# A change to a kernel

A Trainium2 kernel in raw Bass. Each change is traced through the code before it is run; then its result is given, and at the end why.

## The inputs

The reference program's inputs, by name, type and shape:

~~~text
L0_attn_x: float32 [4, 512, 128]
L0_attn_W_in: float32 [576, 128]
L0_attn_dw_weight: float32 [256, 4]
L0_attn_dw_bias: float32 [256]
L0_attn_W_bc: float32 [4096, 256]
L0_attn_W_out: float32 [128, 256]
L0_attn_skip: float32 [256]
L0_attn_A_log: float32 [32, 32]
L0_attn_dt_bias: float32 [32]
L0_ffn_w1_w: float32 [512, 128]
L0_ffn_w1_s: float32 [512]
L0_ffn_w2_w: float32 [512, 128]
L0_ffn_w2_s: float32 [512]
L0_ffn_h1_w: float32 [512, 512]
L0_ffn_h1_s: float32 [512]
L0_ffn_h2_w: float32 [512, 512]
L0_ffn_h2_s: float32 [512]
L0_ffn_w3_w: float32 [128, 512]
L0_ffn_w3_s: float32 [128]
L1_attn_norm_w: float32 [128]
L1_attn_Wq: float32 [128, 1024]
L1_attn_Wkv: float32 [128, 2048]
L1_attn_Wout: float32 [1024, 128]
L1_attn_Wg: float32 [128, 16]
L1_ffn_w1_w: float32 [512, 128]
L1_ffn_w1_s: float32 [512]
L1_ffn_w2_w: float32 [512, 128]
L1_ffn_w2_s: float32 [512]
L1_ffn_h1_w: float32 [512, 512]
L1_ffn_h1_s: float32 [512]
L1_ffn_h2_w: float32 [512, 512]
L1_ffn_h2_s: float32 [512]
L1_ffn_w3_w: float32 [128, 512]
L1_ffn_w3_s: float32 [128]
~~~

## The kernel

This version passes the check below. Parts that the changes do not touch are left out, as marked.

~~~python
from contextlib import ExitStack
import concourse.bass as bass
from concourse import mybir
F32 = mybir.dt.float32
ACT = mybir.ActivationFunctionType
ALU = mybir.AluOpType
AX = mybir.AxisListType
P = 128
B, T, D = 4, 512, 128
TOK = B * T
TILES = TOK // P
TPB = T // P
DI, H, N, KC = 256, 32, 32, 4
DH = DI // H
G4 = 4
HG = H // G4
# ... lines 17 to 27 left out
HEADS, DHEAD = 16, 64
# ... lines 29 to 32 left out
class Kernel:
    def __init__(self, nc, ctx, debug):
# ... lines 35 to 39 left out
        self.ident = ctx.enter_context(nc.sbuf_tensor("ident", [P, P], F32))
        self.ffn_loaded = [nc.alloc_semaphore(f"ffn_loaded{n}") for n in range(2)]
        self.att_loaded = nc.alloc_semaphore("att_loaded")
def tools(nc, ctx):
# ... lines 44 to 49 left out
    def sb(name, *shape):
        return ctx.enter_context(nc.sbuf_tensor(name, list(shape), F32))
# ... lines 52 to 58 left out
def front(k, m, ins, scratch):
    nc = k.nc
    with ExitStack() as ctx:
# ... lines 62 to 103 left out
        after = xp[:].rearrange("p b t -> p (b t)")
# ... lines 105 to 134 left out
        def _(sp):
# ... lines 136 to 154 left out
            for n in range(2):
                f, j = split(MADE[-n])[1:]
# ... lines 157 to 188 left out
        def _(dve):
# ... lines 190 to 192 left out
            for hf in range(2):
                ts = slice(hf * half, (hf + 1) * half)
# ... lines 195 to 202 left out
                dve.tensor_scalar(std[:, ts], mv[:, ts, 1], LN_EPS, None, ALU.add).then_inc(s["vare"], 1)
            for hf in range(2):
                ts = slice(hf * half, (hf + 1) * half)
                dve.wait_ge(s["std"], hf + 1)
                dve.reciprocal(rstd[:, ts], std[:, ts]).then_inc(s["rstd"], 1)
# ... lines 208 to 287 left out
        def _(pe):
# ... lines 289 to 292 left out
            def turn_rows(b):
                for t in range(b * TPB, (b + 1) * TPB):
                    pe.wait_ge(s["xn"], t + 1)
                    pe.transpose(k.bank[b][:, t % TPB * P:(t % TPB + 1) * P], xn[:, t, :],
                                 k.ident[:]).then_inc(s["xnT_ready"], 1)
# ... lines 298 to 317 left out
            for n in range(3):
                pe.wait_ge(s["ab"], 2 * n + 2)
                for h in range(G4):
                    mm = pe.transpose(ABB[n][:, h * P:(h + 1) * P], ab[:, n, h].rearrange("p g t -> p (g t)"), k.ident[:])
# ... lines 322 to 339 left out
            for g in range(TILES // 2):
# ... lines 341 to 344 left out
                for q in range(4):
                    t, c = 2 * g + q // 2, q % 2
                    mm = pe.transpose(BGB[g % 2][:, q * P:(q + 1) * P], m["valueT"][:, c, t * P:(t + 1) * P], k.ident[:])
                mm.then_inc(s["uT_ready"], 1)
            pe.wait_ge(s["pf"], 2)
            for g in range(B):
                if g >= 2:
                    pe.wait_ge(s["pfT_taken"], g - 1)
                for q in range(TPB):
                    mm = pe.transpose(PFB[g % 2][0:PCOL, q * P:(q + 1) * P], pf[:, g * TPB + q, :], k.ident[:])
# ... lines 355 to 359 left out
            def prepare(e):
                t, f, j = split(MADE[e])
# ... lines 362 to 405 left out
        def _(act):
            act.preload_act_table_set("sqrt_and_others")
            for hf in range(2):
                act.wait_ge(s["vare"], hf + 1)
                ts = slice(hf * TILES // 2, (hf + 1) * TILES // 2)
                act.activation(std[:, ts], std[:, ts], ACT.Sqrt).then_inc(s["std"], 1)
# ... lines 412 to 416 left out
            for g in range(B):
                act.wait_ge(s["xnT_ready"], TPB * (g + 1))
                act.copy(xp[:, g, PAD:], k.bank[g][:]).then_inc(s["xnT_taken"], 1)
# ... lines 420 to 441 left out
            act.copy(feL[:], ABB[2][:].rearrange("p (h t) -> p h t", t=P)[:, :, P - 1]).then_inc(s["abT_taken"], 1)
# ... lines 443 to 452 left out
            def u(g):
                act.wait_ge(s["uT_ready"], g + 1)
                act.copy(m["u"][:, 2 * g:2 * g + 2].rearrange("p t c -> p (t c)"), BGB[g % 2][:]).then_inc(s["u"], 1)
            def pft(g):
                act.wait_ge(s["pfT_ready"], g + 1)
                act.copy(pfT[:, g * T:(g + 1) * T], PFB[g % 2][0:PCOL, :]).then_inc(s["pfT_taken"], 1)
# ... lines 459 to 472 left out
            def keep(e):
# ... lines 474 to 477 left out
                act.copy(pre[:, r], BGB[e % 2][:]).then_inc(s["pre_taken"], 1)
# ... lines 479 to 491 left out
            for f in range(2):
                act.mul(m["own"][:, f], k.ident[:], skip[:, f:f + 1]).then_inc(s["own"], 1)
# ... lines 494 to 510 left out
            for n in range(LINKS // 2):
                act.wait_ge(s["ent_ready"], n + 1)
                act.copy(m["ent"][:, 2 * n:2 * n + 2].rearrange("p t f c -> p (t f c)"), k.bank[n % 4][:]).then_inc(s["ent"], 1)
        @block.gpsimd
        def _(pool):
            pool.memset(k.ident[:], 0.0).then_inc(s["tri_set"], 1)
            pool.memset(ones_le[:], 1.0).then_inc(s["tri_set"], 1)
            pool.memset(ones_lt[:], 1.0).then_inc(s["tri_set"], 1)
            pool.wait_ge(s["tri_set"], 3)
            pool.affine_select(out=k.ident[:], in_=k.ident[:], compare_op=ALU.not_equal, fill=1.0, base=0,
                               pattern=[[-1, P]], channel_multiplier=1).then_inc(s["consts"], 1)
            pool.affine_select(out=ones_le[:], in_=ones_le[:], compare_op=ALU.is_ge, fill=0.0, base=0,
                               pattern=[[1, P]], channel_multiplier=-1).then_inc(s["consts"], 1)
            pool.affine_select(out=ones_lt[:], in_=ones_lt[:], compare_op=ALU.is_ge, fill=0.0, base=-1,
                               pattern=[[1, P]], channel_multiplier=-1).then_inc(s["consts"], 1)
            pool.memset(xp[:, :, 0:PAD], 0.0).then_inc(s["consts"], 1)
            pool.wait_ge(s["consts"], 4)
            for f in range(2):
                own = k.ident[0:PCOL, 0:PCOL].rearrange("p (z f i j) -> p z f j i", z=2, f=2, i=G4)[:, :, f]
                pool.tensor_tensor(emask[:, f * 16:(f + 1) * 16].rearrange("p (j i) -> p j i", i=G4), own[:, 0], own[:, 1],
                                   ALU.add).then_inc(s["em"], 1)
            pool.wait_ge(s["em"], 3)
            pool.wait_ge(s["aexp"], 2)
            pool.wait_ge(s["xn"], TILES)
            pool.tensor_tensor(AB[:], alog[:].unsqueeze(1).broadcast_to([PCOL, H, N]),
                               emask[:].unsqueeze(2).broadcast_to([PCOL, H, N]), ALU.mult).then_inc(s["AB"], 1)
            pool.wait_ge(s["AB"], 1)
            pool.wait_ge(s["w_loaded"], 16)
            pool.wait_ge(s["small_loaded"], 48)
            for tap in range(KC):
                pool.tensor_tensor(wk[:, tap], w_in[:, DI + PCOL:], dwb[:, :, tap], ALU.mult).then_inc(s["wk"], 1)
            def alpha(i):
                for q in range(STEPS):
                    if i >= 2:
                        j = STEPS * (i - 2) + q + 1
                        wait_alone(pool, s["rec"], 4 * j + 2 - j % 2, s["Wset"])
                    col = abL[:, :, i * STEPS + q]
                    pool.tensor_tensor(C[:, i % 2, q].rearrange("p (h n) -> p h n", n=N),
                                       col.unsqueeze(2).broadcast_to([P, G4, N]),
                                       A[:].rearrange("p (h n) -> p h n", n=N), ALU.mult).then_inc(s["alpha"], 1)
            pool.wait_ge(s["abT_taken"], 1)
            alpha(0)
            alpha(1)
            def factor(c, f):
                return m["W"][:, :, 4 * f:4 * f + 4, c * G4:(c + 1) * G4]
            def by_head(flat, f):
                return flat.rearrange("p (t f i j) -> p f t j i", t=TILES, f=2, i=G4)[:, f]
            def per_token(flat):
                return flat.rearrange("p (t h) -> p t h", h=H)
            pool.wait_ge(s["exF"], 4)
            pool.wait_ge(s["rdt"], 1)
            pool.wait_ge(s["dt"], 1)
            pool.tensor_tensor(pf[:, :, 0:H], per_token(dt), per_token(dt), ALU.mult).then_inc(s["pf"], 1)
            pool.wait_ge(s["fm"], 1)
            pool.tensor_scalar(pf[:, :, H:PCOL], per_token(fm), 1.0, 1.0, ALU.add, ALU.mult).then_inc(s["pf"], 1)
            alpha(2)
            for f in range(2):
                pool.tensor_tensor(factor(0, f), by_head(rdt, f), by_head(exi, f), ALU.mult).then_inc(s["factors"], 1)
                pool.tensor_copy(factor(1, f), by_head(rdt, f)).then_inc(s["factors"], 1)
            alpha(3)
            for f in range(2):
                pool.memset(factor(2, f), 1.0).then_inc(s["factors"], 1)
                pool.tensor_copy(factor(3, f), by_head(ex[:, 1], f)).then_inc(s["factors"], 1)
            for i in range(4, NBLK):
                alpha(i)
            pool.wait_ge(s["gate_ready"], 2 * B)
            for f in range(2):
                lanes = k.ident[:].rearrange("p (f j t) -> p f t j", f=2, j=4)[:, f]
                pool.tensor_copy(pick[:, f].rearrange("p t (j d) -> p t j d", j=4),
                                 lanes.unsqueeze(3).broadcast_to([P, TILES, 4, DH])).then_inc(s["pick"], 1)
def split(q):
    t, r = divmod(q, HG)
    return t, r // 4, r % 4
def project_unit(pe, m, q, bank):
    t, f, j = split(q)
    for c in range(2):
        w = m["w_bc"][:, c].rearrange("p (f i j c n) -> p f j c i n", f=2, i=4, j=4, c=4)[:, f, j]
        mm = pe.matmul(bank, m["valueT"][:, c, t * P:(t + 1) * P], w, start=(c == 0), stop=(c == 1))
    return mm
def mix(k, m, ins, scratch, weights):
    nc = k.nc
    EARLY = TILES - TPB
    UNITS = TILES * HG
    PAIRS = UNITS // 2
# ... lines 595 to 600 stand in the diff
        rec = sb("rec", P, RL, 2, 8, HN)
        dd = sb("dd", P, RL, 2, HN)
        sq = m["sq"]
        ss = sb("ss", P, 2, 2, 4 * G4)
        nr = sb("nr", P, 2, 2, 4 * G4)
        rn = sb("rn", P, 2, 2, 4 * G4)
        pp = sb("pp", P, 2, 8, HN)
        ct = sb("ct", P, RC, G4, 2 * N)
        bp = sb("bp", P, RB, 3, 2, G4, 2 * N)
        qk = sb("qk", P, RQ, 2, 2, P)
        uz = sb("uz", P, 2, 2, 4 * DIAG)
        hz = sb("hz", P, 2, 4 * DIAG)
        hT = sb("hT", P, 2, 2, 2 * N)
        gs = sb("gs", P, 2, 2 * N)
        tk = sb("tk", P, 2, 2, 2 * N)
        ygc = sb("ygc", P, 2, 2 * N + P)
        oc = sb("oc", P, D)
        yg = sb("yg", P, 2, 2, P)
        nmean = sb("mx_nmean", P, EARLY)
        var = sb("mx_var", P, EARLY)
        std = sb("mx_std", P, EARLY)
        rstd = sb("mx_rstd", P, EARLY)
        eps = sb("mx_eps", P, 1)
        junk = sb("mx_junk", P, D)
        rows = m["gateT"][:, 0].rearrange("p (t d) -> p t d", d=D)
        s = {n: sem("mx_" + n) for n in (
            "bcp", "eps", "mean", "var", "std", "rstd", "row",
            "o_loaded", "bc", "sq", "ss", "root", "rn", "scaled", "prod", "bt", "ca", "ct", "tp", "qk", "s",
            "pm", "masked", "uz", "hz_clear", "yg", "gs", "tk", "hT", "turned", "hz", "yg_done", "out", "oc", "x", "ygc",
            )}
        loaded = [sem(f"mx_tl{r}") for r in range(RL)]
        first = [sem(f"mx_first{u}") for u in range(2)]
        dd_loaded = [sem(f"mx_dd{r}") for r in range(RL)]
        back = sb("back", P, 2, 4 * HN)
        back_loaded = [sem(f"mx_back{r}") for r in range(2)]
        def projected(q):
            return q - sum(e < q for e in PREPARED)
        def fetched(q):
            return sum(e < q for e in PREPARED)
        TP, SE, SO, YG = k.bank[0], k.bank[1], k.bank[2], k.bank[3]
        block = ctx.enter_context(nc.Block())
        def carried(t):
            return t % TPB != 0
        def passes_on(t):
            return t % TPB != TPB - 1
        def links(t, f):
            return 2 * LINKED.index(t) + f
        psi = scratch["psi"].rearrange("(g c) t f -> c t g f", g=HG)
        span = scratch["psi"].rearrange("(g c) t f -> c g (t f)", g=HG)[:, :, 2 * HN:2 * HN + P * REC].rearrange(
            "c g (t f) -> c t g f", f=REC)
        det = scratch["det"].rearrange("c t (g f) -> c t g f", g=HG)
        @block.sync
        def _(sp):
            for n in range(PAIRS):
                t, r = n // 4, n % RL
                g = slice(2 * (n % 4), 2 * (n % 4) + 2)
                if n == RL - 1:
                    sp.dma_start(w_out[:], ins["w_out"].rearrange("(c p) d -> p c d", p=P)).then_inc(s["o_loaded"], 16)
                if n >= RL:
                    sp.wait_ge(s["prod"], 2 * (n - RL) + 2)
                    sp.wait_ge(s["ct"], 2 * (n - RL) + 2)
                if n == 0:
                    for u in range(2):
                        sp.dma_start(rec[:, 0, u, 0:4].rearrange("p c n -> p (c n)"), span[0, :, u]).then_inc(first[u], 16)
                        sp.dma_start(rec[:, 0, u, 4:8].rearrange("p c n -> p (c n)"), psi[0, 1:P + 1, u]).then_inc(first[u], 16)
                else:
                    sp.dma_start(rec[:, r, :, 0:4].rearrange("p g c n -> p g (c n)"), span[t, :, g]).then_inc(loaded[r], 16)
                    sp.dma_start(rec[:, r, :, 4:8].rearrange("p g c n -> p g (c n)"), psi[t, 1:P + 1, g]).then_inc(loaded[r], 16)
                sp.dma_start(dd[:, r], det[t, :, g]).then_inc(dd_loaded[r], 16)
                if 2 * n + 5 in PREPARED:
                    e = PREPARED.index(2 * n + 5)
                    if e >= 2:
                        sp.wait_ge(s["bcp"], e - 1)
                    sp.dma_start(back[:, e % 2], scratch["bcs"][e]).then_inc(back_loaded[e % 2], 16)
            sp.wait_ge(s["bc"], projected(UNITS))
            load_ffn(sp, m, weights, k.ffn_loaded[0])
            sp.wait_ge(k.ffn_loaded[0], FFN_LOADS)
        @block.tensor
        def _(pe):
            def project(q):
                if q in PREPARED:
                    return
                if q >= 4:
                    pe.wait_ge(s["prod"], q - 3)
                project_unit(pe, m, q, k.bank[4 + q % 4][:]).then_inc(s["bc"], 1)
            def turn_both(q):
                pe.wait_ge(s["ct"], q + 1)
# ... lines 688 to 699 stand in the diff
                for pair in range(2):
                    mm = pe.transpose(TP[:, (2 + pair) * P:(3 + pair) * P], bp[:, q // 2 % RB, 0, q % 2, 2 * pair:2 * pair + 2].rearrange("p l n -> p (l n)"),
                                      k.ident[:])
                mm.then_inc(s["tp"], 1)
            def scores(q):
                pe.wait_ge(s["qk"], q + 1)
                if q >= 2:
                    pe.wait_ge(s["pm"], q // 2 * 2)
                for pair in range(2):
                    for l in range(2):
                        lane = slice(64 * l, 64 * l + 64)
                        mm = pe.matmul((SE, SO)[l][:, (q % 2 * 2 + pair) * P:(q % 2 * 2 + pair + 1) * P], qk[lane, q % RQ, 1, pair],
                                       qk[lane, q % RQ, 0, pair])
                mm.then_inc(s["s"], 1)
            def outputs(q):
                t, f, j = split(q)
                pe.wait_ge(s["masked"], q // 2 + 1)
                if j == 0:
# ... lines 718 to 725 stand in the diff
                                   start=(j == 0), stop=(j == 3 and not carried(t)))
                if carried(t):
                    for i in range(4):
                        row = slice(32 * i, 32 * i + 32)
                        mm = pe.matmul(YG[row, 2 * N:2 * N + P], hz[:, f, P * j + 32 * i:P * j + 32 * i + 32], qk[:, q % RQ, 0, i // 2],
                                       start=False, stop=(j == 3))
                if j == 1:
                    for i in range(4):
                        row = slice(32 * i, 32 * i + 32)
                        mm = pe.matmul(YG[row, 2 * N:2 * N + P], m["own"][:, f, row], m["valueT"][:, f, t * P:(t + 1) * P],
                                       start=False, stop=False)
# ... lines 737 to 757 stand in the diff
                    if 2 <= p + LEAD < PAIRS:
# ... lines 759 to 772 stand in the diff
            def square(g):
                q = 2 * g + 1
                if q in PREPARED:
                    e = PREPARED.index(q)
                    act.wait_ge(back_loaded[e % 2], 16 * (e // 2 + 1))
                    act.wait_ge(s["prod"], q - 3)
                    act.copy(k.bank[4 + q % 4][:], back[:, e % 2]).then_inc(s["bcp"], 1)
                    act.wait_ge(s["bcp"], e + 1)
                act.wait_ge(s["bc"], projected(2 * g + 2))
                if g >= 1:
                    act.wait_ge(s["ss"], g)
                act.activation(sq[:], k.banks[:, 4 + 2 * (g % 2):6 + 2 * (g % 2)], ACT.Square).then_inc(s["sq"], 1)
            def root(g):
                act.wait_ge(s["ss"], g + 1)
                if g >= 2:
                    act.wait_ge(s["rn"], 2 * (g - 2) + 1)
                act.activation(nr[:, g % 2], ss[:, g % 2], ACT.Sqrt).then_inc(s["root"], 1)
            def copy_qk(q):
                act.wait_ge(s["tp"], q + 1)
                if q >= RQ:
                    act.wait_ge(s["yg"], q - RQ + 1)
                act.copy(qk[:, q % RQ].rearrange("p a b t -> p (a b t)"), TP[:]).then_inc(s["qk"], 1)
            def copy_scores(p):
                act.wait_ge(s["s"], 2 * p + 2)
                if p >= RB:
                    act.wait_ge(s["yg"], 2 * (p - RB) + 2)
                for l in range(2):
                    act.copy(bp[:, p % RB, 1:].rearrange("p b u (a l) t -> p l (u a) b t", l=2)[:, l],
                             (SE, SO)[l][:].rearrange("p (a b t) -> p a b t", a=4, b=2)).then_inc(s["pm"], 1)
            def take(n):
                act.wait_ge(s["yg"], 4 * n + 4)
                if n >= 2:
                    act.wait_ge(s["yg_done"], n - 1)
                    t, f = divmod(n - 2, 2)
                    if passes_on(t):
                        act.wait_ge(s["gs"], links(t, f) + 1)
                act.copy(ygc[:, n % 2], YG[:, 0:2 * N + P]).then_inc(s["ygc"], 1)
            def spread_state(t, f):
                act.wait_ge(s["turned"], links(t, f) + 1)
                act.wait_ge(s["hz_clear"], 1)
# ... lines 813 to 819 stand in the diff
            def moments(t):
                act.wait_ge(s["x"], t + 1)
                act.activation(junk[:], k.x[:, t], ACT.Copy, scale=-1.0 / D, accum_out=nmean[:, t:t + 1]).then_inc(s["mean"], 1)
                act.wait_ge(s["mean"], t + 1)
                act.activation(junk[:], k.x[:, t], ACT.Square, bias=nmean[:, t:t + 1],
                               accum_out=var[:, t:t + 1]).then_inc(s["var"], 1)
            def deviation(b):
                own = slice(b * TPB, (b + 1) * TPB)
                act.wait_ge(s["eps"], 1)
                act.wait_ge(s["var"], TPB * (b + 1))
                act.activation(std[:, own], var[:, own], ACT.Sqrt, scale=1.0 / D, bias=eps[:, 0:1]).then_inc(s["std"], 1)
            act.sem_inc(s["sq"], 1)
# ... lines 832 to 849 stand in the diff
                        spread_state(t, f)
# ... lines 851 to 857 stand in the diff
                if 0 <= b < B - 1:
                    if i < TPB:
                        moments(b * TPB + i)
                    elif i == TPB:
                        deviation(b)
        @block.vector
        def _(dve):
            def reduce(g):
                dve.wait_ge(s["sq"], g + 1)
                if g >= 2:
                    dve.wait_ge(s["root"], g - 1)
                dve.tensor_reduce(ss[:, g % 2].rearrange("p u a -> p (u a)"), sq[:].rearrange("p u (a n) -> p (u a) n", n=N),
                                  AX.X, ALU.add).then_inc(s["ss"], 1)
            def scale(g):
                t, f, j = split(2 * g)
                hg = 4 * f + j
                b = g % 2
                dve.wait_ge(s["root"], g + 1)
                dve.scalar_tensor_tensor(out=rn[:, 0], in0=nr[:, b], scalar=NORM_EPS, in1=m["W"][:, t, hg:hg + 2],
                                         op0=ALU.add, op1=ALU.mult).then_inc(s["rn"], 1)
                dve.wait_ge(s["rn"], 2 * g + 1)
                dve.reciprocal(rn[:, 1], rn[:, 0]).then_inc(s["rn"], 1)
                dve.wait_ge(s["bc"], projected(2 * g + 2))
                if fetched(2 * g + 2):
                    dve.wait_ge(s["bcp"], fetched(2 * g + 2))
                dve.wait_ge(s["rn"], 2 * g + 2)
                bank = k.banks[:, 4 + 2 * b:6 + 2 * b].rearrange("p u (a n) -> p (u a) n", n=N)
                dve.tensor_tensor(bank, bank, rn[:, 1].rearrange("p u a -> p (u a)").unsqueeze(2).broadcast_to([P, 32, N]),
                                  ALU.mult).then_inc(s["scaled"], 1)
            def products(q):
                n = q // 2
                if n == 0:
                    dve.wait_ge(first[q], 32)
                elif q % 2 == 0:
                    dve.wait_ge(loaded[n % RL], 32 * (n // RL + (n % RL > 0)))
                dve.wait_ge(s["scaled"], q // 2 + 1)
                if q >= 2:
                    dve.wait_ge(s["bt"], q - 1)
                    dve.wait_ge(s["ca"], q - 1)
                sc = k.bank[4 + q % 4][:].rearrange("p (a n) -> p a n", n=HN)
                dve.tensor_tensor(pp[:, q % 2].rearrange("p (a c) n -> p a c n", c=2),
                                  sc.unsqueeze(2).broadcast_to([P, 4, 2, HN]),
                                  rec[:, n % RL, q % 2].rearrange("p (a c) n -> p a c n", c=2), ALU.mult).then_inc(s["prod"], 1)
            def state(t, f):
                n = links(t, f)
                dve.wait_ge(s["ygc"], 2 * t + f + 1)
                if carried(t):
                    dve.wait_ge(s["hT"], links(t - 1, f) + 1)
                    dve.tensor_tensor(gs[:, f], ygc[:, f, 0:2 * N], hT[:, f, 0], ALU.add).then_inc(s["gs"], 1)
                else:
                    dve.tensor_copy(gs[:, f], ygc[:, f, 0:2 * N]).then_inc(s["gs"], 1)
                dve.wait_ge(s["gs"], n + 1)
                dve.tensor_tensor(tk[:, f], m["ent"][:, LINKED.index(t), f].rearrange("p (r c) -> p r c", r=2),
                                  gs[:, f].unsqueeze(1).broadcast_to([P, 2, 2 * N]), ALU.mult).then_inc(s["tk"], 1)
                dve.wait_ge(s["tk"], n + 1)
                if n >= 2:
                    dve.wait_ge(s["turned"], n - 1)
                tv = tk[:, f].rearrange("p r (c n) -> p r c n", c=2)
                dve.tensor_tensor(hT[:, f].rearrange("p a (r n) -> p a r n", r=2),
                                  tv[:, :, 0].unsqueeze(1).broadcast_to([P, 2, 2, N]),
                                  tv[:, :, 1].unsqueeze(1).broadcast_to([P, 2, 2, N]), ALU.add).then_inc(s["hT"], 1)
            def evacuate(t, f):
                tok = slice(t * P, (t + 1) * P)
                dve.wait_ge(s["ygc"], 2 * t + f + 1)
                if t >= 2:
                    dve.wait_ge(s["out"], t - 1)
                dve.tensor_tensor(yg[:, t % 2, f], ygc[:, f, 2 * N:], m["gateT"][:, f, tok], ALU.mult).then_inc(s["yg_done"], 1)
            def invert(b):
                own = slice(b * TPB, (b + 1) * TPB)
                dve.wait_ge(s["std"], b + 1)
                dve.reciprocal(rstd[:, own], std[:, own]).then_inc(s["rstd"], 1)
            dve.memset(eps[:], LN_EPS).then_inc(s["eps"], 1)
            reduce(0)
            scale(0)
            dve.memset(hz[:], 0.0).then_inc(s["hz_clear"], 1)
            for q in range(UNITS):
                products(q)
                g = q // 2 + 1
                if g < PAIRS:
                    if q % 2 == 0:
# ... lines 938 to 940 left out
                if q >= 10 and q % 4 == 2:
                    t, f, j = split(q - 7)
                    if passes_on(t):
# ... lines 944 to 950 left out
        def _(pool):
            def expand_u(t):
                for f in range(2):
                    if t >= 2:
                        pool.wait_ge(s["yg"], HG * (t - 1))
# ... lines 956 to 959 left out
            def residual(t):
                pool.wait_ge(s["oc"], t + 1)
                pool.tensor_tensor(k.x[:, t], k.x[:, t], oc[:], ALU.add).then_inc(s["x"], 1)
# ... lines 963 to 973 left out
            def combine(q):
                pr = pp[:, q % 2]
                pool.wait_ge(s["prod"], q + 1)
                if q // 2 >= RB:
                    pool.wait_ge(s["yg"], 2 * (q // 2 - RB) + 2)
# ... lines 979 to 996 left out
            for p in range(-1, PAIRS):
                if p + 1 < PAIRS:
# ... lines 999 to 1001 left out
                if p + 2 < PAIRS:
# ... lines 1003 to 1030 left out
def ffn(k, m, layer, attention_ins=None, out=None):
# ... lines 1032 to 1044 left out
    with ExitStack() as ctx:
# ... lines 1046 to 1059 left out
        s = {n: sem(f"{n}{tag}") for n in (
            "up", "silu", "gated", "h1", "gelu1", "h2", "gelu2", "out", "added", "w3", "stats", "mv", "vare", "std",
            "rstd", "row", "turned", "xnT", "nrow", "nturned", "nxT", "stored")}
# ... lines 1063 to 1084 left out
        def _(pe):
            def turn(b):
# ... lines 1087 to 1090 left out
                for t in range(TPB):
                    mm = pe.transpose(k.bank[6 + b % 2][:, t * P:(t + 1) * P], rows[:, b * TPB + t], k.ident[:])
                mm.then_inc(s["turned"], 1)
            def turn_next(b):
                pe.wait_ge(s["xnT"], B)
                pe.wait_ge(s["nrow"], TPB * (b + 1))
                for t in range(TPB):
                    mm = pe.transpose(k.bank[6 + b % 2][:, t * P:(t + 1) * P], nrows[:, b * TPB + t], k.ident[:])
# ... lines 1099 to 1102 left out
            for i, (kind, blk, c) in enumerate(plan):
# ... lines 1104 to 1121 left out
                else:
                    src = ha if kind == "h1" else hb
                    pe.wait_ge(s["gated" if kind == "h1" else "gelu1"], KH * (blk + 1))
                    for n in range(2):
                        for q in range(KH):
                            mm = pe.matmul(bank[n][:], h12[:, int(kind == "h2"), q, (c + n) * P:(c + n + 1) * P],
                                           src[:, blk % 2, q], start=(q == 0), stop=(q == KH - 1))
# ... lines 1129 to 1165 left out
        def _(dve):
            def take(b):
                dve.wait_ge(s["turned"], b + 1)
# ... lines 1169 to 1239 left out
def attention(k, m, ins, weights):
    ORDER = (3, 0, 2, 1)
    nc = k.nc
    PAIRS = HEADS // 2
    GROUPS = B * PAIRS
    UNITS = GROUPS * TPB
    COUPLES = UNITS // 2
# ... lines 1247 to 1249 left out
    RA = PAIRS + TPB
# ... lines 1251 to 1253 left out
    with ExitStack() as ctx:
# ... lines 1255 to 1281 left out
        s = {n: sem("at_" + n) for n in (
            "loaded", "tri0", "tri", "g_ready", "gate", "v_ready", "v_taken", "q_ready", "q_taken", "k_ready", "k_taken",
            "s_ready", "masked", "neg", "exped", "rec", "scaled", "tr0", "tr1", "copied0", "copied1", "pv_ready",
            "taken", "o_ready", "added", "sg", "one", "stats", "mv", "vare", "std", "rstd", "row", "turned", "xT", "eps",
# ... lines 1286 to 1298 left out
        def out_tile(g):
            b, pair = divmod(g, PAIRS)
# ... lines 1301 to 1311 left out
        def _(pe):
# ... lines 1313 to 1316 left out
            def project_q(g):
                b, pair = divmod(g, PAIRS)
                pe.matmul(PJ[:], wq[:, pair * P:(pair + 1) * P], xT[:, b * T:(b + 1) * T]).then_inc(s["q_ready"], 1)
            def project_k(g):
                b, pair = divmod(g, PAIRS)
                pe.matmul(OB[:], wkv[:, pair * P:(pair + 1) * P], xT[:, b * T:(b + 1) * T]).then_inc(s["k_ready"], 1)
            def scores(n):
# ... lines 1324 to 1330 left out
                for h in range(2):
                    lane = slice(64 * h, 64 * h + 64)
                    mm = pe.matmul(S[n % 2][:, h, 0:w], qT[lane, g % RQK, it * P:(it + 1) * P], kT[lane, g % RQK, 0:w])
                mm.then_inc(s["s_ready"], 1)
            def turn(n):
                for h in range(2):
# ... lines 1337 to 1339 left out
                    for j in range(tile_of(n) + 1):
                        mm = pe.transpose(TR[h][:, j * P:(j + 1) * P], pr[:, n % RP, h, j * P:(j + 1) * P], k.ident[:])
                    mm.then_inc(tr[h], 1)
            def values(g):
                b, pair = divmod(g, PAIRS)
# ... lines 1345 to 1356 left out
            def project_out(b, t, bank):
                pe.wait_ge(s["taken"], PAIRS * (b + 1))
                for c in range(PAIRS):
                    mm = pe.matmul(bank, attT[:, (PAIRS * b + c) % RA, t * P:(t + 1) * P], wo[:, c], start=(c == 0),
                                   stop=(c == PAIRS - 1))
                mm.then_inc(s["o_ready"], 1)
            def add_pair(c):
                pe.wait_ge(s["taken"], PAIRS * (B - 1) + c + 1)
                for t in range(TPB):
                    mm = pe.matmul(k.bank[t][:, 0:D], attT[:, (PAIRS * (B - 1) + c) % RA, t * P:(t + 1) * P], wo[:, c],
                                   start=(c == 0), stop=(c == PAIRS - 1))
                    if c == PAIRS - 1:
# ... lines 1369 to 1375 left out
            def turn_rows(b):
                pe.wait_ge(s["row"], TPB * (b - 1))
                for t in range(TPB):
                    mm = pe.transpose(TR[b % 2][:, t * P:(t + 1) * P], rows[:, b * TPB + t], k.ident[:])
                mm.then_inc(s["turned"], 1)
# ... lines 1381 to 1383 left out
            for m in range(COUPLES + LAG + 1):
                g, odd = divmod(m, 2)
                b, pair = divmod(g, PAIRS)
# ... lines 1387 to 1441 left out
                if odd and m < COUPLES and out_tile(g):
                    pe.wait_ge(s["q_taken"], min(g + 3, GROUPS))
                    project_out(b - 1, pair - 2, PJ[:, 0:D])
            add_pair(PAIRS - 1)
        @block.scalar
        def _(act):
            def copy_turned(n):
# ... lines 1449 to 1452 left out
                act.copy(prT[:, g % 2, 0, 0:it + 1, it * P:(it + 1) * P],
# ... lines 1454 to 1465 left out
            def take_k(g):
# ... lines 1467 to 1469 left out
                act.copy(kT[:, g % RQK], OB[:]).then_inc(s["k_taken"], 1)
            def take_v(j, bank):
                t, c = chunk(j)
                act.wait_ge(s["v_ready"], j + 1)
                act.copy(v[:, 0, t, c:c + INNER // 2], bank).then_inc(s["v_taken"], 1)
# ... lines 1475 to 1528 left out
        def _(dve):
            def take_v(b, j, bank):
                t, c = chunk(j)
                dve.wait_ge(s["v_ready"], 2 * TPB * b + j + 1)
                if b >= 2:
                    dve.wait_ge(s["pv_ready"], PAIRS * (b - 2) + PAIRS // 2 * (j // TPB + 1))
# ... lines 1535 to 1560 left out
            def take_values(g):
                b, pair = divmod(g, PAIRS)
# ... lines 1563 to 1568 left out
            def take_rows(b):
                dve.wait_ge(s["turned"], b - 1)
# ... lines 1571 to 1587 left out
            for m in range(COUPLES + LAG + 1):
                g, odd = divmod(m, 2)
                b, pair = divmod(g, PAIRS)
# ... lines 1591 to 1623 left out
        def _(pool):
# ... lines 1625 to 1629 left out
            for n in range(UNITS):
                g, it = n // TPB, tile_of(n)
                b, pair = divmod(g, PAIRS)
# ... lines 1633 to 1635 left out
                if n == 2 * PAIRS * TPB:
# ... lines 1637 to 1691 left out
def kernel(**inputs):
# ... lines 1693 to 1699 left out
    arrays = {
# ... lines 1701 to 1705 left out
        "w_out": np.ascontiguousarray(i["L0_attn_W_out"].T),
# ... lines 1707 to 1728 left out
~~~

## The check

Each version is built for the chip and then run in the instruction-level simulator with its race detector on. The run must end, and the outputs must be finite and agree with the reference within bounds. A version can fail by a data race, a semaphore race, a deadlock, NaN or inf, wrong values, a read of memory that it has not written, or a refusal by the build. The simulator fills memory that was never written with NaN and refuses most reads of bytes that still belong to an earlier tile.

## Change 1, to the kernel above

~~~diff
--- before.py
+++ after.py
@@ -595,6 +595,7 @@
     RL, RB, RC, RQ = 3, 3, 2, 4
     LEAD = 4
     DIAG = P + DH
+    STATE = 2 * N + P
     with ExitStack() as ctx:
         sb, sem = tools(nc, ctx)
         w_out = sb("w_out", P, 2, D)
@@ -688,12 +689,6 @@
                 pe.wait_ge(s["bt"], q + 1)
                 if q >= 1:
                     pe.wait_ge(s["qk"], q)
-                if q >= 10 and q % 4 == 2:
-                    t, f, j = split(q - 7)
-                    if passes_on(t):
-                        pe.wait_ge(s["hz"], 2 * (links(t, f) + 1))
-                    if f == 1:
-                        pe.wait_ge(s["oc"], t + 1)
                 for pair in range(2):
                     pe.transpose(TP[:, pair * P:(pair + 1) * P],
                                  ct[:, q % RC, 2 * pair:2 * pair + 2].rearrange("p i n -> p (i n)"), k.ident[:])
@@ -718,8 +713,12 @@
                     pe.wait_ge(s["uz"], 2 * t + 3)
                     if q > 0:
                         pe.wait_ge(s["ygc"], q // 4)
-                    if carried(t):
-                        pe.wait_ge(s["hz"], 2 * (links(t - 1, f) + 1))
+                    if q >= 8:
+                        ts, fs, js = split(q - 6)
+                        if passes_on(ts):
+                            pe.wait_ge(s["hz"], 2 * (links(ts, fs) + 1))
+                        if fs == 1:
+                            pe.wait_ge(s["oc"], ts + 1)
                 for i in range(4):
                     row = slice(32 * i, 32 * i + 32)
                     mm = pe.matmul(YG[row, 0:2 * N + P], uz[:, t % 2, f, P * j + 32 * i:P * j + 32 * i + 32], bp[:, q // 2 % RB, :, q % 2, i],
@@ -737,21 +736,28 @@
                 mm.then_inc(s["yg"], 1)
             def turn_state(t, f):
                 pe.wait_ge(s["hT"], links(t, f) + 1)
-                pe.transpose(TP[:, 0:P], hT[:, f].rearrange("p a n -> p (a n)"), k.ident[:]).then_inc(s["turned"], 1)
+                pe.transpose(YG[:, STATE:STATE + P], hT[:, f].rearrange("p a n -> p (a n)"), k.ident[:]).then_inc(s["turned"], 1)
             def project_out(t):
                 pe.wait_ge(s["yg_done"], 2 * t + 2)
                 if t == 0:
                     pe.wait_ge(s["o_loaded"], 16)
                 for f in range(2):
-                    mm = pe.matmul(TP[:, P:2 * P], yg[:, t % 2, f], w_out[:, f], start=(f == 0), stop=(f == 1))
+                    mm = pe.matmul(YG[:, STATE + P:STATE + 2 * P], yg[:, t % 2, f], w_out[:, f], start=(f == 0), stop=(f == 1))
                 mm.then_inc(s["out"], 1)
             pe.sem_inc(s["bc"], 4)
             for _ in range(4):
                 pe.matmul(SE[:], k.ident[:], m["valueT"][:, 0, 0:4 * P])
-            for p in range(2 - LEAD, PAIRS + 2):
+            for p in range(2 - LEAD, PAIRS + 3):
                 if 0 <= p < PAIRS:
                     scores(2 * p)
                     scores(2 * p + 1)
+                if p >= 4 and p % 2 == 0:
+                    t, f, j = split(2 * (p - 3))
+                    pe.wait_ge(s["ygc"], min(p, PAIRS) // 2)
+                    if passes_on(t):
+                        turn_state(t, f)
+                    if f == 1:
+                        project_out(t)
                 for u in range(2):
                     if 0 <= p + 1 < PAIRS:
                         turn_both(2 * p + 2 + u)
@@ -759,14 +765,6 @@
                         project(2 * (p + LEAD) + u)
                 if 0 <= p < PAIRS:
                     outputs(2 * p)
-                if p >= 3 and p % 2 == 1:
-                    t, f, j = split(2 * (p - 2))
-                    pe.wait_ge(s["qk"], min(2 * p + 4, UNITS))
-                    if passes_on(t):
-                        turn_state(t, f)
-                    if f == 1:
-                        project_out(t)
-                if 0 <= p < PAIRS:
                     outputs(2 * p + 1)
         @block.scalar
         def _(act):
@@ -813,7 +811,7 @@
                 act.wait_ge(s["yg"], HG * t + 4 * f + 4)
                 for l in range(2):
                     lane = slice(64 * l, 64 * l + 64)
-                    src = TP[lane, 0:P].rearrange("p (a l j d) -> p a l j d", a=2, l=2, j=4)[:, :, l]
+                    src = YG[lane, STATE:STATE + P].rearrange("p (a l j d) -> p a l j d", a=2, l=2, j=4)[:, :, l]
                     dst = hz[lane, f].rearrange("p (j e) -> p j e", e=DIAG)[:, :, 0:P].rearrange(
                         "p j (a l e) -> p l a j e", a=2, l=2)[:, l, :, :, 0:DH]
                     act.copy(dst, src).then_inc(s["hz"], 1)
@@ -832,18 +830,13 @@
             root(0)
             square(1)
             root(1)
-            for p in range(2 - LEAD, PAIRS + 2):
+            for p in range(2 - LEAD, PAIRS + 3):
                 if 0 <= p < PAIRS:
                     copy_scores(p)
                 if 2 <= p + LEAD - 1 < PAIRS:
                     root(p + LEAD - 1)
-                if 0 <= p + 1 < PAIRS:
-                    copy_qk(2 * p + 2)
-                    copy_qk(2 * p + 3)
-                if 2 <= p + LEAD < PAIRS:
-                    square(p + LEAD)
-                if p >= 3 and p % 2 == 1:
-                    t, f, j = split(2 * (p - 2))
+                if p >= 4 and p % 2 == 0:
+                    t, f, j = split(2 * (p - 3))
                     if f == 1:
                         act.wait_ge(s["out"], t + 1)
                     if passes_on(t):
@@ -851,7 +844,12 @@
                     if f == 1:
                         if t > 0:
                             act.wait_ge(s["x"], t)
-                        act.copy(oc[:], TP[:, P:2 * P]).then_inc(s["oc"], 1)
+                        act.copy(oc[:], YG[:, STATE + P:STATE + 2 * P]).then_inc(s["oc"], 1)
+                if 0 <= p + 1 < PAIRS:
+                    copy_qk(2 * p + 2)
+                    copy_qk(2 * p + 3)
+                if 2 <= p + LEAD < PAIRS:
+                    square(p + LEAD)
                 if 0 <= p < PAIRS and p % 2 == 1:
                     take(p // 2)
                 b, i = divmod(p - 20, 16)
~~~

### Trace

**Step 1. The diff by hunk.**
- Constants: `STATE = 2 * N + P` = 64 + 128 = 192.
- `turn_both`: drops the waits on `hz` and `oc` that stood before writes to `TP` (bank 0).
- `outputs`, at `j == 0`: the `carried(t)` wait on `hz` is replaced, for `q >= 8`, by waits on `hz` and `oc` for `split(q - 6)`.
- `turn_state` and `project_out`: targets move from `TP[:, 0:2P]` to `YG` (bank 3), columns 192:320 and 320:448.
- PE loop: runs to `PAIRS + 3`. The state/out section moves to even `p >= 4`, ahead of `turn_both` and `outputs`, with a wait on `ygc` in place of `qk`.
- `spread_state`: source becomes `YG`.
- ACT loop: runs to `PAIRS + 3`. The same section moves to even p, ahead of `copy_qk` and `square`; the `oc` copy reads `YG`.

**Step 2. Bounds and operands.** `SE[:]` receives `4 * P` = 512 columns, so a bank is 512 fp32; the last new column is 447. Each write stays in one bank. TensorE writes PSUM and ScalarE reads it, which the units allow. `STATE` is defined in `mix` before the closures run. The lane slices 0:64 and 64:128 agree on source and destination.

**Step 3. Index of the section.** UNITS = 16·8 = 128 and PAIRS = 64. Name group n = units 4n..4n+3, with n = 2t + f. At p = 2n, `split(2 * (p - 3))` is unit 4n−6, which lies in group n−2. First, p = 4: unit 2, group 0 (t=0, f=0). Middle, p = 34: unit 62, group 15 (t=7, f=1); t=7 passes nothing on, so only the output projection runs. Last, p = 66: unit 126, group 31 (t=15, f=1), only the projection. The old trip ended at p = 65 on the same group, so the extra trip loses and repeats nothing. PE and ACT have the same range and condition.

**Step 4. Do the flags in `YG` destroy a partial sum?** The Trainium skill's PSUM page says that a `first_mm` write clears written-bits over the whole bank in the quadrants written. `project_out` has `start=(f == 0)` on all four quadrants. An open `outputs` group would lose its sum. The section stands at p = 2n before `outputs(4n)`; the last unit issued was 4n−1, with j = 3, where the group stops. The next one starts with `start=(j == 0)`. No group is open. Within the section, `turn_state` comes first and `project_out`'s start follows, clearing bits but not data; both projection matmuls are adjacent. Each group begins with a start, so nothing sums onto stale data; column ranges 0:192, 192:320 and 320:448 are disjoint, so no result overwrites another.

**Step 5. Can PE write bank 3 while ACT reads it?** That would be a collision even in other columns. There are three readers.
- `take(n-1)` reads `YG[:, 0:192]`. At p = 2n PE has `pe.wait_ge(s["ygc"], min(p, PAIRS) // 2)`, so ygc >= n, met when take(n−1) completes. For p = 2, `outputs(4)` waits `ygc >= 1`. At p = 64 and 66 the value is 32, take(31).
- `spread_state` waits on `turned`. With f = 1, `project_out` follows the transpose into the same bank. ACT first does `act.wait_ge(s["out"], t + 1)`, so the read begins after those matmuls.
- The `oc` copy follows that same wait.

The next PE write is `outputs(4n)`. It waits through `split(q - 6)` = unit 4n−6, the very group of step 3: `hz >= 2 * (links + 1)`, matching two increments per spread, and `oc >= ts + 1` when fs = 1. At q = 8 that is group 0. When a group neither passes on nor has f = 1, nothing was written or read. After p = 62 no `outputs` remain; p = 64 (t=15, f=0) does nothing, and p = 66 writes after its p = 62 readers were awaited by `outputs(124)`. These reads are ordered.

**Step 6. Is the dropped `carried(t)` wait still met?** Group n needs state (t−1, f) = group n−2. The new wait names group n−2, and `passes_on(t-1)` equals `carried(t)`. The `hz` value is the same. Overwriting hz early is barred by `act.wait_ge(s["yg"], HG * t + 4 * f + 4)`.

**Step 7. Dropped waits around `TP`.** Only `turn_both` writes `TP` now, and only `copy_qk` reads it in the printed lines. `pe.wait_ge(s["qk"], q)` holds unit q until copy_qk(q−1) is done. The removed `qk` wait in the section guarded `TP` alone; `scores(q)` still waits `qk >= q + 1` before qk is used.

**Step 8. A cycle at PE, p = 2n?** `turn_state` needs hT of group n−2. DVE's visible condition `q % 4 == 2` with `split(q - 7)` places it after products(4n+2); the body there is left out.
- products(4n+2) needs bt and ca up to combine(4n). PE has issued turns through 4n+1 and `outputs` through 4n−1. Its scaling needs root(2n+1), ACT trip 2n−2, already past.
- state(n−2) needs take(n−2), ACT trip 2n−3, and `turned` for the link two back, PE trip at most 2n−4.
- For n = 2: products(10), take(0) at p = 1. Nothing needs PE beyond p = 4.

No wait leads back.

**Step 9. ACT, p = 2n.** root(2n+3) now stands before the state copy. It needs reduce(2n+3), hence products(4n+4), hence combine(4n+2): whose yg limit is 2(2n+1−3)+2 = 4n−2, past at PE. Square(2n+3) ran at ACT trip 2n−1. Then `out`, `turned` and the copies need PE's section, which precedes PE's turn_both(4n+3), the one that awaits copy_qk(4n+2); for t > 0 the `oc` copy also waits `x >= t`. Moving the section ahead of `copy_qk` on both engines therefore agrees.

**Step 10. Pool.** `residual(t)` waits `oc >= t + 1`. ACT's oc copy moves from p = 4t+5 to 4t+6 and now needs root there, so combine(8t+14) must not stand behind residual(t) in the Pool queue. The old order needed combine up to 8t+13. The Pool call sites are left out, so the one-unit difference stays unverified. The visible consumer, `moments(t)`, starts at p = 20 while oc(0) comes at p = 6, which leaves residual ample room to lie later. `act.wait_ge(s["x"], t)` comes one trip later than before and is looser.

**Step 11. Buffer reuse.** `oc` is rewritten only after x >= t. hT is rewritten after `turned`; yg after `out >= t - 1`, with project_out(t−2) at PE trip 4t−2, well before evacuate(t, ·). All waits are on single-engine counters, in order.

**Step 12. Weighing.** No certain fault was found. The riskiest new use is that of `YG` columns 192:448 between two PE output groups: PE's writes are closed in front by `pe.wait_ge(s["ygc"], min(p, PAIRS) // 2)`, and ACT's reads by its waits on `turned` and `out` in front and the `hz`/`oc` waits in `outputs` behind. What remains is the unseen place of `residual` on Pool, a possible deadlock. The forecast is a pass.

Verdict before the run: it passes the check (chance of passing: 80 in 100).

### Result

The version passed the check. It also gave the right result on a Trainium2 chip.

## Why change 1 passed

A near version deadlocked:

~~~text
DeadlockException: Deadlock detected!
simulate(): machine quiescent with 6 timeline(s) still parked — deadlock:
  Core 0: PE is stuck at I-6491 (EventSemaphore, just before kernel.py:745): mx_ygc (Sem138) is 32 and must be >= 33. Everything found on this core that adds to it has run; ACT I-7967 (TensorCopy, kernel.py:807) is the last in program order.
  Core 0: SP is stuck at I-10749 (EventSemaphore, just after kernel.py:1028): barrier_Pool_Activation_PE_DVE_SP_release (Sem97) is 0 and must be >= 1. PL I-10752 (EventSemaphore, just before kernel.py:47) would add 4, but comes 4 instructions after I-10736, where PL is stuck; 7 more instructions would add to it.
[cut]
~~~

From that version to this one:

~~~diff
--- before.py
+++ after.py
@@ -754,5 +754,5 @@
                 if p >= 4 and p % 2 == 0:
                     t, f, j = split(2 * (p - 3))
-                    pe.wait_ge(s["ygc"], p // 2)
+                    pe.wait_ge(s["ygc"], min(p, PAIRS) // 2)
                     if passes_on(t):
                         turn_state(t, f)
~~~

The easiest place to break is bank 3, `YG`. It now holds the output columns 0:192, the turned state at 192:320 and the projection at 320:448, so TensorE must not write any of it while ScalarE reads. The Trainium skill's PSUM page counts such a meeting by bank and quadrant, whatever the columns.

In front, `pe.wait_ge(s["ygc"], min(p, PAIRS) // 2)` makes PE wait for the last `take` before `turn_state` or `project_out` writes. Behind, the `hz` and `oc` waits in `outputs` at `j == 0` hold the next group until the state and projection have been read. Inside the section, ACT waits for `out` before `spread_state` when `f == 1`.

The count must also be reachable. `take(p // 2)` runs for odd p from 1 to 63, so `ygc` ends at 32. The loop to `PAIRS + 3` has a last even trip at p = 66. The near version's `p // 2` asked for 33 there, and its message says just that: `mx_ygc` "is 32 and must be >= 33", with every increment run. SP's barrier wait follows from the stall. The cap asks for 32 at p = 64 and p = 66. This follows from the code and the message.

The trace in hindsight. The forecast was right. Step 5 decided it: it named the waits on both sides of `YG` and found 32 at p = 64 and 66, the value the near version overshot.

Step 5 is false in "After p = 62 no `outputs` remain": p = 63 still issues `outputs(126)` and `outputs(127)`. Unit 124 is only the last with `j == 0`; the p = 66 write still follows `take(31)`, so the conclusion stands.

Steps 8 and 9 leaned on the left-out DVE loop body, and step 10 on the left-out Pool call sites. Step 10 also overstates the room left to `residual`: well before `moments` at p = 20, the `oc` copy for t = 1 at p = 10 waits `x >= 1`, which is `residual(0)`. The pass settles step 10's open doubt for this kernel: the place of `residual` made no deadlock.

To carry over. When a loop is lengthened to drain a pipeline, recompute each wait value on the extra trips against the total that the producer's own guard allows; and when results move into a bank that another engine reads, find the wait before and after the new writes.
